# A change to a kernel

A Trainium2 kernel in raw Bass. Each change is traced through the code before it is run; then its result is given, and at the end why.

## The inputs

From the reference program:

~~~python
kernel_name = 'mk_adaln_ffn_d2_seqx_r4_e2e80c'
~~~

The reference program's inputs, by name, type and shape:

~~~text
x: float32 [32, 64, 1024]
cond_512: float32 [32, 128]
L0_cond_weights: float32 [4, 64, 64, 3]
L0_cond_biases: float32 [4, 64]
L0_cond_mod_w: float32 [4, 64, 128]
L0_cond_mod_b: float32 [4, 64]
L0_ffn_A: float32 [64, 16, 1024]
L0_ffn_B: float32 [64, 1024, 16]
L0_ffn_Wr: float32 [64, 1024]
L1_cond_weights: float32 [4, 64, 64, 3]
L1_cond_biases: float32 [4, 64]
L1_cond_mod_w: float32 [4, 64, 128]
L1_cond_mod_b: float32 [4, 64]
L1_ffn_qweight: int32 [128, 1024]
L1_ffn_scales: float32 [1024, 1]
L1_ffn_zeros: float32 [1024, 1]
L1_ffn_bias: float32 [1024]
~~~

## The kernel

This version passes the check below. Parts that the changes do not touch are left out, as marked.

~~~python
from contextlib import ExitStack
import numpy as np
import concourse.bass as bass
import concourse.mybir as mybir
F32 = mybir.dt.float32
F32R = mybir.dt.float32r
I32 = mybir.dt.int32
ALU = mybir.AluOpType
ACT = mybir.ActivationFunctionType
AX = mybir.AxisListType
class Buffers:
    pass
B, C, D = 32, 64, 1024
STYLE = 128
# ... lines 15 to 20 stand in the diff
TAPS = 3
LAYERS = 4
SCALE = 1.0 / float(np.sqrt(C * TAPS ** 2))
# ... lines 24 to 30 stand in the diff
            return outer.enter_context(nc.semaphore(name))
        def tensor(stack, name, shape, dt):
            return stack.enter_context(nc.sbuf_tensor(name, shape, dt))
        conv_ps = [outer.enter_context(nc.psum_tensor(f"conv_ps{i}", [P, 512], F32)) for i in range(2)]
        fold_ps = [outer.enter_context(nc.psum_tensor(f"fold_ps{i}", [P, 512], F32)) for i in range(2)]
# ... lines 36 to 46 stand in the diff
        scale1, bias1, scale2, scale3, bias4 = [tensor(outer, n, [P, B], F32) for n in ("scale1", "bias1", "scale2", "scale3", "bias4")]
        cond_edge = tensor(outer, "cond_edge", [P, 2, B], F32)
        x_in = [tensor(outer, f"x_in{a}", [P, D + 2], F32) for a in range(2)]
        x_scratch = nc.dram_tensor("x_after_first", [NPAIR, P, D], F32, kind="Internal").ap()
        S = Buffers()
        S.link = sem("link")
        S.small_loaded = sem("small_loaded")
        S.edges_clear = sem("edges_clear")
        S.edges_loaded = sem("edges_loaded")
        S.ident_ready = sem("ident_ready")
        S.style_turned = sem("style_turned")
        S.sums_ready = sem("sums_ready")
        S.sums_turned = sem("sums_turned")
        S.style_T_ready = sem("style_T_ready")
        S.style_done = sem("style_done")
        S.images_ready = sem("images_ready")
        S.images_turned = sem("images_turned")
        S.style_sq_ready = sem("style_sq_ready")
        S.squares_done = sem("squares_done")
        S.tables_ready = sem("tables_ready")
        S.inner_done = sem("inner_done")
        S.inner_ready = sem("inner_ready")
        S.tiles_hi = sem("tiles_hi")
        S.root_ready = sem("root_ready")
        S.tiles_ready = sem("tiles_ready")
        S.bias4_ready = sem("bias4_ready")
        S.edge_ready = sem("edge_ready")
        S.edge_done = sem("edge_done")
        S.edges_done = sem("edges_done")
        S.fold3_done = sem("fold3_done")
        S.fold_in_hi = sem("fold_in_hi")
        S.fold_in_ready = sem("fold_in_ready")
        S.fold3_ready = sem("fold3_ready")
# ... lines 80 to 85 stand in the diff
        S.xin_loaded1 = sem("xin_loaded1")
        S.layer1_done = sem("layer1_done")
        S.xin_hi = sem("xin_hi")
        S.xin_split = sem("xin_split")
        S.cond_ready = sem("cond_ready")
        S.layer1_scaled = sem("layer1_scaled")
        S.layer1_hi = sem("layer1_hi")
        S.layer1_ready = sem("layer1_ready")
        S.pads_ready = sem("pads_ready")
        S.turned = sem("turned")
        S.xt_hi = sem("xt_hi")
        S.xt_ready = sem("xt_ready")
        S.scored = sem("scored")
        S.x1_ready = sem("x1_ready")
        S.hidden_done = sem("hidden_done")
        S.gated = sem("gated")
        S.gated_turned = sem("gated_turned")
        S.hgt_ready = sem("hgt_ready")
        S.out_done = sem("out_done")
        S.top_max = sem("top_max")
        S.exp_ready = sem("exp_ready")
        S.hgt_hi = sem("hgt_hi")
        S.tail = sem("tail")
        S.res_loaded = sem("res_loaded")
        S.rowsum_done = sem("rowsum_done")
        S.rowsum_read = sem("rowsum_read")
        S.biased = sem("biased")
        S.y_ready = sem("y_ready")
        S.weights_lo = sem("weights_lo")
        S.router_loaded = sem("router_loaded")
        S.weights_turned = sem("weights_turned")
        S.x1_stored = sem("x1_stored")
# ... lines 118 to 123 stand in the diff
        S.nibble_ready = sem("nibble_ready")
        S.a_loaded = [sem(f"a_loaded{i}") for i in range(3)]
        S.b_loaded = [sem(f"b_loaded{i}") for i in range(3)]
        x_pairs = t["x"].rearrange("(p two) c d -> p (two c) d", two=2)
        out_pairs = t["out"].rearrange("(p two) c d -> p (two c) d", two=2)
        def low(out, whole, hi):
            return nc.vector.tensor_tensor(out, whole, hi.bitcast(F32), ALU.subtract)
# ... lines 131 to 135 left out
        def products(out, stationary, hi, lo, moving_hi, moving_lo):
            n = len(stationary)
            for i, w in enumerate(stationary):
                nc.tensor.matmul(out, hi[:, w, :], moving_hi(i), start=(i == 0), stop=False)
                nc.tensor.matmul(out, hi[:, w, :], moving_lo(i), start=False, stop=False)
                last = nc.tensor.matmul(out, lo[:, w, :], moving_hi(i), start=False, stop=(i == n - 1))
            return last
        def setup_buffers(stack, L):
            T = lambda n, s, d=F32: tensor(stack, f"L{L}_{n}", s, d)
# ... lines 145 to 186 left out
        def setup_tensor(pe, L, s):
# ... lines 188 to 204 left out
            for q in range(2):
                for f in range(2):
                    j = 2 - 2 * q + f
                    for i, ps in enumerate((conv_ps[0][:, 0:2 * P], conv_ps[0][:, 2 * P:4 * P])):
                        nc.tensor.transpose(ps[:, q * P + f * C:q * P + (f + 1) * C],
# ... lines 210 to 222 stand in the diff
            for l in range(LAYERS):
                last = nc.tensor.matmul(turn_ps[0][:, 256 + l * B:256 + (l + 1) * B], s.wsum_T[:, l].rearrange("i two o -> i (two o)"),
# ... lines 225 to 239 left out
            return w[:, tile, :].rearrange("p (f o) -> p f o", f=2)[:, halves, :]
# ... lines 241 to 247 stand in the diff
        def setup_scalar(act, L, s):
# ... lines 249 to 256 left out
            nc.scalar.activation(s.root[:, :], turn_ps[0][:, 256:256 + LAYERS * B], ACT.Sqrt, bias=eps_col[:, 0:1],
                                 scale=SCALE * SCALE).then_inc(S.root_ready, 1)
        def setup_vector(v, L, s):
# ... lines 260 to 290 left out
            V.tensor_tensor(s.up[C:P, 0:6, :], s.blur[2][C:P, 1:7, :], s.blur[2][C:P, 0:6, :], ALU.add).then_inc(S.images_ready, 1)
# ... lines 292 to 296 left out
            for l in range(LAYERS):
                last = V.tensor_scalar(style_tab[:, l, :], turn_ps[0][:, 64 + l * B:64 + (l + 1) * B], s.mod_b[:, l:l + 1], None, ALU.add)
# ... lines 299 to 305 stand in the diff
            v.wait_ge(S.root_ready, n)
            demod = demod_tab[:, :, :].rearrange("o l b -> o (l b)")
            V.tensor_scalar(s.var[:, :], turn_ps[0][:, 256:256 + LAYERS * B], SCALE * SCALE, EPS, ALU.mult, ALU.add)
# ... lines 309 to 331 left out
        def edge_tensor(pe, L, s):
            n = L + 1
            flat = lambda ap: ap.rearrange("p s j b -> p s (j b)")
            part = lambda w, k: (lambda i: flat(w[k][:, :, i:i + 3, :]))
            sides = lambda ps, j: ps[:, 0:2 * j * B].rearrange("p (s j) -> p s j", s=2)
            pe.wait_ge(S.tiles_ready, n)
            pe.wait_ge(S.edge_ready, 4 * L + 1)
            products(sides(prod_ps[0], 3), (0, 1), w1_hi, w1_lo, part(s.edge_hi, 0), part(s.edge_lo, 0)).then_inc(S.edge_done, 1)
# ... lines 340 to 346 stand in the diff
            pe.wait_ge(S.edge_ready, 4 * L + 4)
# ... lines 348 to 351 left out
        def edge_vector(v, L, s):
# ... lines 353 to 397 left out
            V.tensor_scalar(cond_edge[:, :, :], cond_edge[:, :, :], bias_tab[:, 3:4], None, ALU.add).then_inc(S.edges_done, 1)
        def at(tab, c, a, bufs):
            n = 2 * c + a - bufs.first_sample
            return tab[:, n:n + 1] if isinstance(n, int) else tab[:, bass.ds(n, 1)]
        def conv_buffers(stack, L):
            T = lambda n, s, d=F32R: tensor(stack, f"L{L}_{n}", s, d)
            b = Buffers()
# ... lines 405 to 460 stand in the diff
                v.wait_ge(S.layer1_done, 2 * c + a - 1)
            src = x_in[a][:, 0:D + 2].rearrange("p (j two) -> p two j", two=2)[:, 0, :]
            sc = at(style_tab[:, 0, :], c, a, bufs)
            nc.vector.tensor_scalar(bufs.x_hi[a][:, :], src, sc, None, ALU.mult).then_inc(S.xin_hi, 1)
            v.wait_ge(S.xin_hi, 2 * c + a + 1)
            nc.vector.scalar_tensor_tensor(out=bufs.x_lo[a][:, :], in0=src, scalar=sc, in1=bufs.x_hi[a][:, :].bitcast(F32),
                                           op0=ALU.mult, op1=ALU.subtract).then_inc(S.xin_split, 1)
        def pe_layer1(pe, c, a, bufs, first=False):
# ... lines 469 to 471 left out
            cut = lambda w: (lambda i: w[a][:, i:i + H])
            products(conv_ps[a][:, :], (0, 1), w1_hi, w1_lo, cut(bufs.x_hi), cut(bufs.x_lo)).then_inc(S.layer1_done, 1)
        def act_layer1(act, c, a, bufs):
            act.wait_ge(S.layer1_done, 2 * c + a + 1)
            act.nop(nofuse=True)
            ps, hi = conv_ps[a], bufs.h_hi[a]
            nc.scalar.activation(ps[:, :], ps[:, :], ACT.Identity, bias=at(bias1, c, a, bufs), scale=at(scale1, c, a, bufs)).then_inc(S.layer1_scaled, 1)
            act.wait_ge(S.layer1_scaled, 2 * c + a + 1)
            nc.scalar.activation(hi[0:C, 1:H + 1], ps[0:C, :], ACT.Identity)
            nc.scalar.activation(hi[C:P, 2:H + 2], ps[C:P, :], ACT.Identity).then_inc(S.layer1_hi, 1)
        def dve_layer1(v, c, a, bufs):
            v.wait_ge(S.layer1_hi, 2 * c + a + 1)
# ... lines 484 to 493 stand in the diff
            nc.scalar.activation(bufs.cond[:, a, 1:H - 1], conv_ps[a][:, 1:H - 1], ACT.Identity, bias=at(bias4, c, a, bufs),
                                 scale=at(demod_tab[:, LAYERS - 1, :], c, a, bufs))
            n = 2 * c + a - bufs.first_sample
            ends = cond_edge[:, :, n:n + 1] if isinstance(n, int) else cond_edge[:, :, bass.ds(n, 1)]
            nc.scalar.activation(bufs.cond[:, a, 0:H:H - 1], ends.rearrange("p s u -> p (s u)"), ACT.Identity).then_inc(S.cond_ready, 1)
        def dve_pads(v, bufs):
            for a in range(2):
                for w in (bufs.h_hi[a], bufs.h_lo[a]):
                    nc.vector.memset(w[0:C, 0:1].bitcast(F32), 0.0)
# ... lines 503 to 508 stand in the diff
                pe.wait_ge(S.cond_ready, 2 * f + a + 1)
# ... lines 510 to 513 left out
        def act_turn(act, f, bufs):
            for a in range(2):
                act.wait_ge(S.turned, 2 * f + a + 1)
                nc.scalar.activation(bufs.xt_hi[:, :, a * C:(a + 1) * C], turn_ps[a][:, :].rearrange("p (k o) -> p k o", k=KT),
                                     ACT.Identity).then_inc(S.xt_hi, 1)
        def dve_turn(v, f, bufs):
            for a in range(2):
                v.wait_ge(S.xt_hi, 2 * f + a + 1)
                low(bufs.xt_lo[:, :, a * C:(a + 1) * C], turn_ps[a][:, :].rearrange("p (k o) -> p k o", k=KT),
# ... lines 523 to 533 stand in the diff
            cols = slice(n * 512, (n + 1) * 512)
            for k in range(KT):
# ... lines 536 to 554 left out
        def act_exp(act, f, bufs):
            act.wait_ge(S.top_max, f + 1)
            nc.scalar.activation(bufs.gate_exp[:, :], bufs.scores[:, :], ACT.Exp, bias=bufs.neg_max[:, 0:1]).then_inc(S.exp_ready, 1)
# ... lines 558 to 564 stand in the diff
            V = nc.vector
            n = [0]
            def step(ins):
                n[0] += 1
# ... lines 569 to 576 stand in the diff
            step(V.max(bufs.top[:, 8:16], bufs.rest[:, :]))
            step(V.match_replace(bufs.rest2[:, :], bufs.top[:, 8:16], bufs.rest[:, :], LOWEST))
# ... lines 579 to 584 left out
        def dve_gate(v, f, n, bufs):
# ... lines 586 to 588 left out
            nc.vector.tensor_tensor(shape(bufs.gated[:, n * 512:(n + 1) * 512]), shape(prod_ps[n][:, :]),
                                    bufs.gate[:, experts].unsqueeze(2).broadcast_to([P, NE // 2, RANK]), ALU.mult).then_inc(S.gated, 1)
# ... lines 591 to 598 stand in the diff
                cols = slice(n * 512, (n + 1) * 512)
                v.wait_ge(S.out_done, 2 * f + n + 1)
# ... lines 601 to 613 stand in the diff
                nc.tensor.matmul(prod_ps[n][:, :], bufs.xt_hi[:, k, :], bufs.quant[:, k, cols], start=(k == 0), stop=False)
                last = nc.tensor.matmul(prod_ps[n][:, :], bufs.xt_lo[:, k, :], bufs.quant[:, k, cols], start=False, stop=(k == KT - 1))
            last.then_inc(S.out_done, 1)
        def dve_rowsum(v, f, bufs):
            v.wait_ge(S.rowsum_done, f - NPAIR + 1)
            nc.vector.tensor_scalar(bufs.neg_sum[:, :], turn_ps[0][:, 0:1], -1.0, None, ALU.mult).then_inc(S.rowsum_read, 1)
        def dve_second_residual(v, f, bufs):
# ... lines 621 to 627 left out
            for n in range(2):
                cols = slice(n * 512, (n + 1) * 512)
                v.wait_ge(S.out_done, 2 * f + n + 1)
                nc.vector.tensor_tensor(bufs.scaled[:, cols], prod_ps[n][:, :], bufs.scales[:, cols], ALU.mult).then_inc(S.x1_ready, 1)
            v.wait_ge(S.x1_ready, 2 * f + 3)
            nc.vector.tensor_tensor(bufs.res[:, :], bufs.res[:, :], bufs.scaled[:, :], ALU.add).then_inc(S.y_ready, 1)
# ... lines 634 to 640 stand in the diff
        buf0.neg_max, buf0.norm = T0("neg_max", [P, 1]), T0("norm", [P, 3])
        buf0.cond = T0("cond0", [P, 2, H])
        A_RING, B_RING = 3, 3
        SETUP_WORDS = 13300
        with ExitStack() as stage:
            a_nat = tensor(stage, "a_nat", [P, A_RING, D], F32)
            set0 = setup_buffers(stage, 0)
            used = 4 * (A_RING * D + SETUP_WORDS)
            tensor(stage, "gap", [P, 8 * KT * D - used], mybir.dt.uint8)
# ... lines 650 to 656 stand in the diff
        T1 = lambda n, s, d=F32: tensor(level1, n, s, d)
# ... lines 658 to 664 stand in the diff
        buf1.xt_hi, buf1.xt_lo = T1("xt_hi1", [P, KT, P], F32R), T1("xt_lo1", [P, KT, P], F32R)
# ... lines 666 to 669 left out
        FIRST_B = 1 + 2 * KT
        position = lambda k: slice(2 * P * (k // 2) + k % 2, 2 * P * (k // 2 + 1), 2)
# ... lines 672 to 678 stand in the diff
        def group_in(n):
# ... lines 680 to 698 left out
        def sp_load(sp, c, first):
            src = x_pairs if first else x_scratch
            for a in range(2):
                rows = src[c if first else c - NPAIR, a * C:(a + 1) * C, :]
# ... lines 703 to 705 left out
        block = outer.enter_context(nc.Block())
        @block.sync
        def _(sp):
# ... lines 709 to 729 left out
            for dst, src in ((buf1.scales, t["L1_ffn_scales"].rearrange("o u -> u o")), (buf1.zeros, t["L1_ffn_zeros"].rearrange("o u -> u o")),
                             (buf1.bias, t["L1_ffn_bias"].rearrange("(u o) -> u o", u=1))):
                sp.dma_start(dst[:, :], src.broadcast_to([P, D])).then_inc(S.consts_loaded, 16)
# ... lines 733 to 736 left out
        def _(pool):
            nc.gpsimd.memset(ident[:, :], 0.0).then_inc(S.ident_clear, 1)
            nc.gpsimd.memset(eps_col[:, :], EPS).then_inc(S.ident_ready, 1)
# ... lines 740 to 745 stand in the diff
                pool.wait_ge(S.x1_ready, 2 * i + 3)
                pool.dma_start(x_scratch[i], buf0.res[:, :]).then_inc(S.x1_stored, 16)
                pool.wait_ge(S.x1_stored, 16 * i + 16)
                pool.dma_start(buf0.res[:, :], x_pairs[i + 1]).then_inc(S.res_loaded, 16)
            pool.wait_ge(S.x1_ready, 2 * NPAIR + 1)
            pool.dma_start(x_scratch[NPAIR - 1], buf0.res[:, :]).then_inc(S.x1_stored, 16)
            pool.wait_ge(S.x1_stored, 16 * NPAIR)
# ... lines 753 to 765 left out
            pool.dma_start(out_pairs[NPAIR - 1], buf1.res[:, :]).then_inc(S.y_stored, 16)
            pool.wait_ge(S.y_stored, 16 * NPAIR)
        @block.tensor
        def _(pe):
            def first_pair(L, s, bufs):
                c = L * NPAIR
                setup_tensor(pe, L, s)
# ... lines 773 to 807 stand in the diff
            pe.wait_ge(S.x1_ready, 2 * NPAIR + 1)
            first_pair(1, set1, buf1)
            pe.wait_ge(S.quant_ready, 1)
            with pe.Fori(NPAIR, 2 * NPAIR - 1) as i:
                c = i + 1
                pe_layer1(pe, c, 0, buf1)
# ... lines 814 to 833 stand in the diff
            def first_pair(L, s, bufs):
                c = L * NPAIR
# ... lines 836 to 846 stand in the diff
                    act_cond(act, c, a, bufs)
            first_pair(0, set0, buf0)
            for n in range(len(GROUPS)):
                act.wait_ge(S.weights_turned, n + 1)
                nc.scalar.activation(group_out(n, True), group_in(n), ACT.Identity).then_inc(S.weights_hi, 1)
# ... lines 852 to 887 stand in the diff
        @block.vector
# ... lines 889 to 932 stand in the diff
            dve_gate(v, f, 0, buf0)
            dve_gate(v, f, 1, buf0)
            dve_gated_turn(v, f, buf0)
# ... lines 936 to 942 stand in the diff
                nc.vector.tensor_scalar(n[:, :], packed[:, :], 4 * k, 15, ALU.logical_shift_right, ALU.bitwise_and).then_inc(S.nibble_ready, 1)
                v.wait_ge(S.nibble_ready, k + 1)
# ... lines 945 to 967 stand in the diff
# ... lines 968 to 979 left out
~~~

## The check

Each version is built for the chip and then run in the instruction-level simulator with its race detector on. The run must end, and the outputs must be finite and agree with the reference within bounds. A version can fail by a data race, a semaphore race, a deadlock, NaN or inf, wrong values, a read of memory that it has not written, or a refusal by the build. The simulator fills memory that was never written with NaN and refuses most reads of bytes that still belong to an earlier tile. The race detector takes semaphore waits and drains, with what follows from them, as order. Queue order serves between TensorE's matmuls and transposes, except in the row-tile case below; on another engine it does not order a compute instruction's write after an earlier compute instruction's read, whatever the distance. It also counts as data races, when nothing orders them, two engines on one PSUM bank and 32-partition quadrant, reads included; two matmuls from different row tiles of one tiling mode into one bank and quadrant; and two Pool instructions in which different Q7 cores both read or both write the same 16 partitions, the cores being counted from each operand's start partition. A wait on an engine's compute instruction covers its earlier compute instructions. Most reads of SBUF or PSUM bytes last written under another tensor's name are refused, padding included.

## Change 1, to the kernel above

~~~diff
--- before.py
+++ after.py
@@ -15,6 +15,7 @@
 P = 128
 NPAIR = B // 2
 H = D // 2
+DOWN_PAIRS, R_PAIRS, E_PAIRS = 3, 4, 4
 NE, RANK = 64, 16
 KR = NE * RANK
 KT = D // P
@@ -24,7 +25,6 @@
 EPS = 1e-8
 LORA_SCALE = 2.0
 LOWEST = -3.0e38
-PACK = 8
 def program(nc, t):
     with ExitStack() as outer:
         def sem(name):
@@ -36,11 +36,12 @@
         prod_ps = [outer.enter_context(nc.psum_tensor(f"prod_ps{i}", [P, 512], F32)) for i in range(2)]
         turn_ps = [outer.enter_context(nc.psum_tensor(f"turn_ps{i}", [P, 512], F32)) for i in range(2)]
         ident = tensor(outer, "ident", [P, P], F32)
+        spread = tensor(outer, "spread", [P, 3, C], F32)
         eps_col = tensor(outer, "eps_col", [P, 1], F32)
         w1_hi, w1_lo = tensor(outer, "w1_hi", [P, 2, P], F32R), tensor(outer, "w1_lo", [P, 2, P], F32R)
         fold3_hi, fold3_lo = tensor(outer, "fold3_hi", [P, 2, P], F32R), tensor(outer, "fold3_lo", [P, 2, P], F32R)
-        fold2_hi, fold2_lo = tensor(outer, "fold2_hi", [P, 4, P], F32R), tensor(outer, "fold2_lo", [P, 4, P], F32R)
-        down_T = tensor(outer, "down_T", [P, 4 * C], F32)
+        fold2_hi, fold2_lo = tensor(outer, "fold2_hi", [P, 5, P], F32R), tensor(outer, "fold2_lo", [P, 5, P], F32R)
+        down_T = tensor(outer, "down_T", [P, DOWN_PAIRS, C], F32)
         style_tab = tensor(outer, "style_tab", [P, LAYERS, B], F32)
         demod_tab = tensor(outer, "demod_tab", [P, LAYERS, B], F32)
         bias_tab = tensor(outer, "bias_tab", [P, LAYERS], F32)
@@ -80,6 +81,10 @@
         S.fold2_done = sem("fold2_done")
         S.fold3_hi = sem("fold3_hi")
         S.fold2_ready = sem("fold2_ready")
+        S.fold2_lo = sem("fold2_lo")
+        S.partial_scores = sem("partial_scores")
+        S.parts_copied = sem("parts_copied")
+        S.sums_reduced = sem("sums_reduced")
         S.cond_done = sem("cond_done")
         S.fold2_hi = sem("fold2_hi")
         S.xin_loaded0 = sem("xin_loaded0")
@@ -118,6 +123,7 @@
         S.quant_loaded = sem("quant_loaded")
         S.consts_loaded = sem("consts_loaded")
         S.ident_clear = sem("ident_clear")
+        S.spread_ready = sem("spread_ready")
         S.y_stored = sem("y_stored")
         S.quant_ready = sem("quant_ready")
         S.weights_hi = sem("weights_hi")
@@ -210,13 +216,15 @@
                                             s.same[i][:, j:j + 2, :].rearrange("o j i -> o (j i)"), ident[0:C, 0:C])
             for q in range(4):
                 for f in range(2):
-                    j = 2 * q + 2 * f
-                    nc.tensor.transpose(conv_ps[1][:, q * P + f * C:q * P + (f + 1) * C],
-                                        s.up[0:C, j:j + 2, :].rearrange("o j i -> o (j i)"), ident[0:C, 0:C])
                     j = 2 + 2 * q - 2 * f
                     nc.tensor.transpose(fold_ps[0][:, q * P + f * C:q * P + (f + 1) * C],
                                         s.down[:, j:j + 2, :].rearrange("o j i -> o (j i)"), ident[0:C, 0:C])
-                j = 7 - 2 * q
+            for q in range(5):
+                out = conv_ps[1][:, q * P:(q + 1) * P] if q < 4 else fold_ps[1][:, 2 * P:3 * P]
+                for f, j in enumerate((max(2 * q - 1, 0), min(2 * q + 1, 8))):
+                    nc.tensor.transpose(out[:, f * C:(f + 1) * C], s.up[0:C, j:j + 2, :].rearrange("o j i -> o (j i)"), ident[0:C, 0:C])
+            for q in range(DOWN_PAIRS):
+                j = 2 + 2 * (DOWN_PAIRS - 1 - q)
                 last = nc.tensor.transpose(fold_ps[1][:, q * C:(q + 1) * C], s.down[:, j:j + 2, :].rearrange("o j i -> o (j i)"), ident[0:C, 0:C])
             last.then_inc(S.images_turned, 1)
             pe.wait_ge(S.style_sq_ready, n)
@@ -241,7 +249,7 @@
         def turned_parts(s, hi):
             flat = lambda w: w.rearrange("p q m -> p (q m)")
             w1, f2, f3, w = (w1_hi, fold2_hi, fold3_hi, s.w_hi) if hi else (w1_lo, fold2_lo, fold3_lo, s.w_lo)
-            pairs = [(flat(w1[:, :, :]), conv_ps[0][:, 0:2 * P]), (flat(f2[:, :, :]), conv_ps[1][:, :]),
+            pairs = [(flat(w1[:, :, :]), conv_ps[0][:, 0:2 * P]), (flat(f2[:, 0:4, :]), conv_ps[1][:, :]), (f2[:, 4, :], fold_ps[1][:, 2 * P:3 * P]),
                      (flat(f3[:, :, :]), s.same3[:, :, :].rearrange("p j i -> p (j i)")),
                      (flat(w[:, 0:2, :]), conv_ps[0][:, 2 * P:4 * P]), (flat(w[:, 2:6, :]), fold_ps[0][:, :])]
             return pairs + [(up_part(w, i), s.up[:, UP_PARTS[i][2], :]) for i in range(len(UP_PARTS))]
@@ -299,7 +307,7 @@
             link(v, last)
             V.tensor_tensor(s.style_sq[:, :, :], style_tab[:, :, :], style_tab[:, :, :], ALU.mult).then_inc(S.style_sq_ready, 1)
             v.wait_ge(S.tiles_hi, n)
-            V.tensor_copy(down_T[:, :], fold_ps[1][:, 0:4 * C])
+            V.tensor_copy(down_T[:, :, :].rearrange("p q i -> p (q i)"), fold_ps[1][:, 0:DOWN_PAIRS * C])
             for (out, whole), (hi, _) in zip(turned_parts(s, False), turned_parts(s, True)):
                 last = low(out, whole, hi)
             last.then_inc(S.tiles_ready, 1)
@@ -340,7 +348,7 @@
             pe.wait_ge(S.edge_ready, 4 * L + 2)
             two = lambda w: (lambda i: flat(w[1][:, :, i:i + 2, :]))
             for m in range(2):
-                last = products(sides(prod_ps[m], 2), (6 + 0 + 2 * m, 7 + 2 * m), s.w_hi, s.w_lo, two(s.edge_hi), two(s.edge_lo))
+                last = products(sides(prod_ps[m], 2), (6 + 2 * m, 7 + 2 * m), s.w_hi, s.w_lo, two(s.edge_hi), two(s.edge_lo))
             last.then_inc(S.edge_done, 1)
             pe.wait_ge(S.edge_ready, 4 * L + 3)
             products(sides(prod_ps[0], 3), (0, 1), s.w_hi, s.w_lo, part(s.edge_hi, 2), part(s.edge_lo, 2)).then_inc(S.edge_done, 1)
@@ -405,56 +413,77 @@
             b.first_sample = B * L
             b.x_hi, b.x_lo = [T(f"x_hi{a}", [P, H + 1]) for a in range(2)], [T(f"x_lo{a}", [P, H + 1]) for a in range(2)]
             b.h_hi, b.h_lo = [T(f"h_hi{a}", [P, H + 3]) for a in range(2)], [T(f"h_lo{a}", [P, H + 3]) for a in range(2)]
-            b.v_hi, b.v_lo = T("v_hi", [P, 4 * C]), T("v_lo", [P, 4 * C])
-            b.r_hi, b.r_lo = T("r_hi", [P, 5 * C]), T("r_lo", [P, 5 * C])
-            b.e_hi, b.e_lo = [T(f"e_hi{a}", [P, 4, P]) for a in range(2)], [T(f"e_lo{a}", [P, 4, P]) for a in range(2)]
+            b.v_hi, b.v_lo = T("v_hi", [P, DOWN_PAIRS, 2, C]), T("v_lo", [P, DOWN_PAIRS, 2, C])
+            b.r_hi, b.r_lo = T("r_hi", [P, R_PAIRS, 2, C]), T("r_lo", [P, R_PAIRS, 2, C])
+            b.e_hi, b.e_lo = T("e_hi", [P, E_PAIRS, 2, P]), T("e_lo", [P, E_PAIRS, 2, P])
             return b
-        def act_fold_start(act, c, a, bufs, first=False):
+        def act_fold_start(act, c, bufs, first=False):
             if not first:
-                act.wait_ge(S.fold3_done, 2 * c + a)
+                act.wait_ge(S.fold3_done, c)
                 act.nop(nofuse=True)
-            nc.scalar.activation(bufs.v_hi[:, :], down_T[:, :], ACT.Identity, scale=at(scale3, c, a, bufs)).then_inc(S.fold_in_hi, 1)
-        def dve_fold_start(v, c, a, bufs):
-            v.wait_ge(S.fold_in_hi, 2 * c + a + 1)
-            nc.vector.scalar_tensor_tensor(out=bufs.v_lo[:, :], in0=down_T[:, :], scalar=at(scale3, c, a, bufs), in1=bufs.v_hi[:, :].bitcast(F32),
-                                           op0=ALU.mult, op1=ALU.subtract).then_inc(S.fold_in_ready, 1)
-        def pe_fold3(pe, c, a, bufs, first=False):
-            pe.wait_ge(S.fold_in_ready, 2 * c + a + 1)
+            for a in range(2):
+                nc.scalar.activation(bufs.v_hi[:, :, a, :], down_T[:, :, :], ACT.Identity, scale=at(scale3, c, a, bufs)).then_inc(S.fold_in_hi, 1)
+        def dve_fold_start(v, c, bufs):
+            for a in range(2):
+                v.wait_ge(S.fold_in_hi, 2 * c + a + 1)
+                nc.vector.scalar_tensor_tensor(out=bufs.v_lo[:, :, a, :], in0=down_T[:, :, :], scalar=at(scale3, c, a, bufs),
+                                               in1=bufs.v_hi[:, :, a, :].bitcast(F32), op0=ALU.mult, op1=ALU.subtract).then_inc(S.fold_in_ready, 1)
+        def pe_fold3(pe, c, bufs, first=False):
+            pe.wait_ge(S.fold_in_ready, 2 * c + 2)
             if not first:
-                pe.wait_ge(S.fold3_ready, 2 * c + a)
-            for n, (tile, at_col) in enumerate(((0, C), (1, 0))):
-                out = fold_ps[0][:, at_col:at_col + 4 * C]
-                for i, (w, v) in enumerate(((fold3_hi, bufs.v_hi), (fold3_hi, bufs.v_lo), (fold3_lo, bufs.v_hi))):
-                    last = nc.tensor.matmul(out, w[:, tile, :], v[:, :], start=(n == 0 and i == 0), stop=(n == 1 and i == 2), skip_group_check=True)
+                pe.wait_ge(S.fold3_ready, 2 * c)
+            flat = lambda w: w[:, :, :, :].rearrange("p q a i -> p (q a i)")
+            hi, lo = flat(bufs.v_hi), flat(bufs.v_lo)
+            for n, first_block in enumerate((1, 0)):
+                out = fold_ps[0][:, first_block * P:(first_block + DOWN_PAIRS) * P]
+                for i, (w, v) in enumerate(((fold3_hi, hi), (fold3_hi, lo), (fold3_lo, hi))):
+                    last = nc.tensor.matmul(out, w[:, n, :], v, start=(n == 0 and i == 0), stop=(n == 1 and i == 2), skip_group_check=True)
             last.then_inc(S.fold3_done, 1)
-        def act_fold3(act, c, a, bufs, first=False):
-            act.wait_ge(S.fold3_done, 2 * c + a + 1)
+        def fold3_out(a):
+            return fold_ps[0][:, :].rearrange("p (m a i) -> p m a i", m=R_PAIRS, a=2)[:, :, a, :]
+        def act_fold3(act, c, bufs, first=False):
+            act.wait_ge(S.fold3_done, c + 1)
             if not first:
-                act.wait_ge(S.fold2_done, 2 * c + a)
+                act.wait_ge(S.fold2_done, c)
             act.nop(nofuse=True)
-            nc.scalar.activation(bufs.r_hi[:, :], fold_ps[0][:, 0:5 * C], ACT.Identity, scale=at(scale2, c, a, bufs)).then_inc(S.fold3_hi, 1)
-        def dve_fold3(v, c, a, bufs):
-            v.wait_ge(S.fold3_hi, 2 * c + a + 1)
-            nc.vector.scalar_tensor_tensor(out=bufs.r_lo[:, :], in0=fold_ps[0][:, 0:5 * C], scalar=at(scale2, c, a, bufs), in1=bufs.r_hi[:, :].bitcast(F32),
-                                           op0=ALU.mult, op1=ALU.subtract).then_inc(S.fold3_ready, 1)
-        def pe_fold2(pe, c, a, bufs, first=False):
-            pe.wait_ge(S.fold3_ready, 2 * c + a + 1)
+            for a in range(2):
+                nc.scalar.activation(bufs.r_hi[:, :, a, :], fold3_out(a), ACT.Identity, scale=at(scale2, c, a, bufs)).then_inc(S.fold3_hi, 1)
+        def dve_fold3(v, c, bufs):
+            for a in range(2):
+                v.wait_ge(S.fold3_hi, 2 * c + a + 1)
+                nc.vector.scalar_tensor_tensor(out=bufs.r_lo[:, :, a, :], in0=fold3_out(a), scalar=at(scale2, c, a, bufs),
+                                               in1=bufs.r_hi[:, :, a, :].bitcast(F32), op0=ALU.mult, op1=ALU.subtract).then_inc(S.fold3_ready, 1)
+        FOLD2 = [(0, 0, 0), (2, 0, 1), (4, 0, 2), (1, 1, 1), (3, 1, 2)]
+        def pe_fold2(pe, c, bufs, first=False):
+            pe.wait_ge(S.fold3_ready, 2 * c + 2)
             if not first:
-                pe.wait_ge(S.fold2_ready, 2 * c + a)
-            for n in range(4):
-                out = fold_ps[1][:, n * C:(n + 5) * C]
+                pe.wait_ge(S.fold2_hi, 2 * c)
+                pe.wait_ge(S.fold2_ready, c)
+            for n, (tile, m, block) in enumerate(FOLD2):
+                out = fold_ps[1][:, block * P:(block + 2) * P]
                 for i, (w, r) in enumerate(((fold2_hi, bufs.r_hi), (fold2_hi, bufs.r_lo), (fold2_lo, bufs.r_hi))):
-                    last = nc.tensor.matmul(out, w[:, n, :], r[:, :], start=(n == 0 and i == 0), stop=(n == 3 and i == 2), skip_group_check=True)
+                    last = nc.tensor.matmul(out, w[:, tile, :], r[:, m:R_PAIRS:2, :, :], start=(n == 0 and i == 0),
+                                            stop=(n == len(FOLD2) - 1 and i == 2), skip_group_check=True)
             last.then_inc(S.fold2_done, 1)
-        def act_fold2(act, c, a, bufs, first=False):
-            act.wait_ge(S.fold2_done, 2 * c + a + 1)
+        def act_fold2(act, c, bufs, first=False):
+            act.wait_ge(S.fold2_done, c + 1)
             if not first:
-                act.wait_ge(S.cond_done, 2 * c + a - 1)
-            nc.scalar.activation(bufs.e_hi[a][:, :, :].rearrange("p q m -> p (q m)"), fold_ps[1][:, :], ACT.Identity).then_inc(S.fold2_hi, 1)
-        def dve_fold2(v, c, a, bufs):
-            v.wait_ge(S.fold2_hi, 2 * c + a + 1)
-            flat = lambda w: w[a][:, :, :].rearrange("p q m -> p (q m)")
-            low(flat(bufs.e_lo), fold_ps[1][:, :], flat(bufs.e_hi)).then_inc(S.fold2_ready, 1)
+                act.wait_ge(S.cond_done, 2 * c)
+            flat = lambda ap: ap.rearrange("p q a m -> p (q a) m")
+            blocks = fold_ps[1][:, :].rearrange("p (q o) -> p q o", o=C)
+            hi = bufs.e_hi
+            nc.scalar.activation(flat(hi[:, :, :, 0:C]), blocks, ACT.Identity).then_inc(S.fold2_hi, 1)
+            nc.scalar.activation(flat(hi[0:C, :, :, C:P]), blocks[C:P], ACT.Identity)
+            nc.scalar.activation(flat(hi[C:P, 0:E_PAIRS - 1, :, C:P]), blocks[0:C, 2:2 * E_PAIRS], ACT.Identity).then_inc(S.fold2_hi, 1)
+        def dve_fold2(v, c, bufs):
+            flat = lambda ap: ap.rearrange("p q a m -> p (q a) m")
+            blocks = fold_ps[1][:, :].rearrange("p (q o) -> p q o", o=C)
+            v.wait_ge(S.fold2_hi, 2 * c + 1)
+            lo = bufs.e_lo
+            low(flat(lo[:, :, :, 0:C]), blocks, flat(bufs.e_hi[:, :, :, 0:C])).then_inc(S.fold2_lo, 1)
+            v.wait_ge(S.fold2_lo, c + 1)
+            nc.vector.tensor_copy(flat(lo[0:C, :, :, C:P]), flat(lo[C:P, :, :, 0:C]).bitcast(F32))
+            nc.vector.tensor_copy(flat(lo[C:P, 0:E_PAIRS - 1, :, C:P]), flat(lo[0:C, 1:E_PAIRS, :, 0:C]).bitcast(F32)).then_inc(S.fold2_ready, 1)
         def dve_split(v, c, a, bufs, first=False):
             v.wait_ge((S.xin_loaded0, S.xin_loaded1)[a], 32 * (c + 1))
             if not first:
@@ -484,10 +513,12 @@
             low(bufs.h_lo[a][0:C, 1:H + 1], conv_ps[a][0:C, :], bufs.h_hi[a][0:C, 1:H + 1])
             low(bufs.h_lo[a][C:P, 2:H + 2], conv_ps[a][C:P, :], bufs.h_hi[a][C:P, 2:H + 2]).then_inc(S.layer1_ready, 1)
         def pe_cond(pe, c, a, bufs):
-            pe.wait_ge(S.fold2_ready, 2 * c + a + 1)
+            if a == 0:
+                pe.wait_ge(S.fold2_hi, 2 * c + 2)
+                pe.wait_ge(S.fold2_ready, c + 1)
             pe.wait_ge(S.layer1_ready, 2 * c + a + 1)
             cut = lambda w: (lambda q: w[a][:, q:q + H])
-            products(conv_ps[a][:, :], (3, 2, 1, 0), bufs.e_hi[a], bufs.e_lo[a], cut(bufs.h_hi), cut(bufs.h_lo)).then_inc(S.cond_done, 1)
+            products(conv_ps[a][:, :], (3, 2, 1, 0), bufs.e_hi[:, :, a, :], bufs.e_lo[:, :, a, :], cut(bufs.h_hi), cut(bufs.h_lo)).then_inc(S.cond_done, 1)
         def act_cond(act, c, a, bufs):
             act.wait_ge(S.cond_done, 2 * c + a + 1)
             act.nop(nofuse=True)
@@ -503,6 +534,8 @@
                     nc.vector.memset(w[0:C, H + 1:H + 3].bitcast(F32), 0.0)
                     nc.vector.memset(w[C:P, 0:2].bitcast(F32), 0.0)
                     last = nc.vector.memset(w[C:P, H + 2:H + 3].bitcast(F32), 0.0)
+            for w in (bufs.e_hi, bufs.e_lo):
+                last = nc.vector.memset(w[C:P, E_PAIRS - 1, :, C:P].bitcast(F32), 0.0)
             last.then_inc(S.pads_ready, 1)
         def pe_turn(pe, f, bufs, packed):
             for a in range(2):
@@ -523,11 +556,17 @@
                     bufs.xt_hi[:, :, a * C:(a + 1) * C]).then_inc(S.xt_ready, 1)
         def pe_scores(pe, f, bufs):
             pe.wait_ge(S.xt_ready, 2 * f + 2)
-            for part, (xt, wr) in enumerate(((bufs.xt_hi, bufs.wr_hi), (bufs.xt_hi, bufs.wr_lo), (bufs.xt_lo, bufs.wr_hi))):
-                for k in range(KT):
-                    last = nc.tensor.matmul(turn_ps[0][:, 0:NE], xt[:, k, :], wr[:, k, :],
-                                            start=(part == 0 and k == 0), stop=(part == 2 and k == KT - 1))
-            last.then_inc(S.scored, 1)
+            for k in range(KT):
+                last = nc.tensor.matmul(turn_ps[0][:, 0:2 * P], bufs.wr[:, k, :], bufs.xt[:, k, :, :], start=(k == 0), stop=(k == KT - 1))
+            last.then_inc(S.partial_scores, 1)
+        def act_scores(act, f, bufs):
+            act.wait_ge(S.partial_scores, f + 1)
+            act.wait_ge(S.scored, f + 1)
+            nc.scalar.activation(bufs.score_parts[:, :], turn_ps[0][:, 0:2 * P], ACT.Identity).then_inc(S.parts_copied, 1)
+        def pe_score_sum(pe, f, bufs):
+            pe.wait_ge(S.parts_copied, f + 1)
+            nc.tensor.matmul(turn_ps[1][:, 0:NE], bufs.score_parts[:, 0:P], spread[:, 1, :], start=True, stop=False)
+            nc.tensor.matmul(turn_ps[1][:, 0:NE], bufs.score_parts[0:NE, P:2 * P], spread[0:NE, 1, :], start=False, stop=True).then_inc(S.scored, 1)
         def pe_hidden(pe, f, n, bufs):
             if n == 0:
                 pe.wait_ge(S.x1_ready, 2 * f + 1)
@@ -558,7 +597,7 @@
         def act_gated_turn(act, f, bufs):
             for n in range(2):
                 act.wait_ge(S.gated_turned, 2 * f + n + 1)
-                nc.scalar.activation(bufs.xt_hi[:, 4 * n:4 * n + 4, :].rearrange("p k o -> p (k o)"), turn_ps[n][:, :],
+                nc.scalar.activation(bufs.xt_hi[:, 4 * n:4 * n + 4, :], turn_ps[n][:, :].rearrange("p (k o) -> p k o", k=4),
                                      ACT.Identity).then_inc(S.hgt_hi, 1)
         TOP_STEPS = 9
         def dve_route(v, f, bufs):
@@ -569,8 +608,8 @@
                 ins.then_inc(S.tail, 1)
                 v.wait_ge(S.tail, TOP_STEPS * f + n[0])
                 v.nop(nofuse=True)
-            v.wait_ge(S.scored, f + 1)
-            step(V.tensor_copy(bufs.scores[:, :], turn_ps[0][:, 0:NE]))
+            v.wait_ge(S.scored, f + 2)
+            step(V.tensor_copy(bufs.scores[:, :], turn_ps[1][:, 0:NE]))
             step(V.max(bufs.top[:, 0:8], bufs.scores[:, :]))
             V.tensor_scalar(bufs.neg_max[:, :], bufs.top[:, 0:1], -1.0, None, ALU.mult).then_inc(S.top_max, 1)
             step(V.match_replace(bufs.rest[:, :], bufs.top[:, 0:8], bufs.scores[:, :], LOWEST))
@@ -591,8 +630,8 @@
         def dve_gated_turn(v, f, bufs):
             for n in range(2):
                 v.wait_ge(S.hgt_hi, 2 * f + n + 1)
-                low(bufs.xt_lo[:, 4 * n:4 * n + 4, :].rearrange("p k o -> p (k o)"), turn_ps[n][:, :],
-                    bufs.xt_hi[:, 4 * n:4 * n + 4, :].rearrange("p k o -> p (k o)")).then_inc(S.hgt_ready, 1)
+                low(bufs.xt_lo[:, 4 * n:4 * n + 4, :], turn_ps[n][:, :].rearrange("p (k o) -> p k o", k=4),
+                    bufs.xt_hi[:, 4 * n:4 * n + 4, :]).then_inc(S.hgt_ready, 1)
         def dve_first_residual(v, f, bufs):
             v.wait_ge(S.res_loaded, 16 * (f + 1))
             for n in range(2):
@@ -601,13 +640,17 @@
                 nc.vector.scalar_tensor_tensor(out=bufs.res[:, cols], in0=prod_ps[n][:, :], scalar=bufs.norm[:, 2:3], in1=bufs.res[:, cols],
                                                op0=ALU.mult, op1=ALU.add).then_inc(S.x1_ready, 1)
         def pe_rowsum(pe, f, bufs):
-            pe.wait_ge(S.xt_ready, 2 * f + 2)
-            for i, xt in enumerate((bufs.xt_hi, bufs.xt_lo)):
-                for k in range(KT):
-                    last = nc.tensor.matmul(turn_ps[0][:, 0:2], xt[:, k, :], bufs.ones[:, :], start=(i + k == 0), stop=(i == 1 and k == KT - 1))
+            pe.wait_ge(S.sums_reduced, f - NPAIR + 1)
+            for a in range(2):
+                to_rows = spread[:, 1 - a:3 - a, :].rearrange("p t o -> p (t o)")
+                last = nc.tensor.matmul(turn_ps[0][:, 0:1], to_rows, bufs.sums[:, a:a + 1], start=(a == 0), stop=(a == 1))
             last.then_inc(S.rowsum_done, 1)
+        def dve_reduce(v, f, bufs):
+            v.wait_ge(S.cond_ready, 2 * f + 2)
+            nc.vector.tensor_reduce(bufs.sums[:, :], bufs.cond[:, :, :], AX.X, ALU.add).then_inc(S.sums_reduced, 1)
         def pe_quant(pe, f, n, bufs):
             if n == 0:
+                pe.wait_ge(S.xt_ready, 2 * f + 2)
                 pe.wait_ge(S.x1_ready, 2 * f + 1)
             cols = slice(n * 512, (n + 1) * 512)
             for k in range(KT):
@@ -634,7 +677,7 @@
         level0 = ExitStack()
         buf0 = conv_buffers(level0, 0)
         T0 = lambda n, s, d=F32: tensor(level0, n, s, d)
-        buf0.wr_hi, buf0.wr_lo = T0("wr_hi", [P, KT, NE], F32R), T0("wr_lo", [P, KT, NE], F32R)
+        buf0.wr = T0("wr", [P, KT, 2 * NE], F32R)
         buf0.a_hi, buf0.a_lo = T0("a_hi", [P, KT, KR], F32R), T0("a_lo", [P, KT, KR], F32R)
         buf0.scores, buf0.rest, buf0.rest2, buf0.chosen = T0("scores", [P, NE]), T0("rest", [P, NE]), T0("rest2", [P, NE]), T0("chosen", [P, NE])
         buf0.gate_exp, buf0.gate, buf0.top = T0("gate_exp", [P, NE]), T0("gate", [P, NE]), T0("top", [P, 2 * 8])
@@ -650,7 +693,9 @@
             b_nat = tensor(stage, "b_nat", [P, B_RING, KT, P], F32)
             wr_nat = tensor(stage, "wr_nat", [NE, D], F32)
         buf0.b_hi, buf0.b_lo = T0("b_hi", [P, KT, D], F32R), T0("b_lo", [P, KT, D], F32R)
-        buf0.xt_hi, buf0.xt_lo, buf0.res = T0("xt_hi0", [P, KT, P], F32R), T0("xt_lo0", [P, KT, P], F32R), T0("res0", [P, D])
+        buf0.xt, buf0.res = T0("xt0", [P, KT, 2, P], F32R), T0("res0", [P, D])
+        buf0.xt_hi, buf0.xt_lo = buf0.xt[:, :, 0, :], buf0.xt[:, :, 1, :]
+        buf0.score_parts = T0("score_parts", [P, 2 * P])
         buf0.gated = buf0.cond[:, :, :].rearrange("p a h -> p (a h)")
         level0.close()
         level1 = ExitStack()
@@ -658,7 +703,7 @@
         buf1 = conv_buffers(level1, 1)
         set1 = setup_buffers(level1, 1)
         packed, nibble = T1("packed", [P, D], I32), [T1(f"nibble{i}", [P, D], I32) for i in range(2)]
-        buf1.ones, buf1.neg_sum = T1("ones", [P, 2], F32R), T1("neg_sum", [P, 1])
+        buf1.sums, buf1.neg_sum = T1("sums", [P, 2]), T1("neg_sum", [P, 1])
         buf1.quant = T1("quant", [P, KT, D], F32R)
         buf1.scales, buf1.zeros, buf1.bias = T1("scales", [P, D]), T1("zeros", [P, D]), T1("bias", [P, D])
         buf1.scaled, buf1.cond, buf1.res = T1("scaled", [P, D]), T1("cond1", [P, 2, H]), T1("res1", [P, D])
@@ -672,7 +717,7 @@
         def group_out(n, hi):
             kind, g, h = GROUPS[n]
             if kind == "r":
-                return (buf0.wr_hi if hi else buf0.wr_lo)[:, :, :]
+                return buf0.wr[:, :, 0:NE] if hi else buf0.wr[:, :, NE:2 * NE]
             if kind == "a":
                 return (buf0.a_hi if hi else buf0.a_lo)[:, 4 * h:4 * h + 4, g * P:(g + 1) * P]
             return (buf0.b_hi if hi else buf0.b_lo)[:, g, h * 512:(h + 1) * 512]
@@ -740,6 +785,11 @@
             pool.wait_ge(S.ident_clear, 1)
             nc.gpsimd.affine_select(out=ident[:, :], in_=ident[:, :], compare_op=ALU.not_equal, fill=1.0, base=0,
                                     pattern=[[-1, P]], channel_multiplier=1).then_inc(S.ident_ready, 1)
+            nc.gpsimd.memset(spread[:, :, :], 0.0).then_inc(S.ident_clear, 1)
+            pool.wait_ge(S.ident_clear, 2)
+            pool.wait_ge(S.ident_ready, 2)
+            for rows in (slice(0, C), slice(C, P)):
+                nc.gpsimd.tensor_copy(spread[rows, 1, :], ident[rows, rows]).then_inc(S.spread_ready, 1)
             pool.wait_ge(S.weights_turned, len(GROUPS))
             pool.dma_start(buf0.res[:, :], x_pairs[0]).then_inc(S.res_loaded, 16)
             with pool.Fori(0, NPAIR - 1) as i:
@@ -773,35 +823,36 @@
                 inner_tensor(pe, L, s)
                 edge_tensor(pe, L, s)
                 pe.wait_ge(S.tiles_ready, L + 1)
+                pe_fold3(pe, c, bufs, c == 0)
                 for a in range(2):
-                    pe_fold3(pe, c, a, bufs, c + a == 0)
                     pe_layer1(pe, c, a, bufs, c == 0)
-                    pe_fold2(pe, c, a, bufs, c + a == 0)
+                pe_fold2(pe, c, bufs, c == 0)
                 for a in range(2):
                     pe_cond(pe, c, a, bufs)
             first_pair(0, set0, buf0)
             pe_turn_weights(pe)
             pe.wait_ge(S.weights_lo, len(GROUPS))
+            pe.wait_ge(S.spread_ready, 2)
             with pe.Fori(0, NPAIR - 1) as i:
                 c = i + 1
                 pe_layer1(pe, c, 0, buf0)
                 pe_turn(pe, i, buf0, False)
                 pe_layer1(pe, c, 1, buf0)
-                pe_fold3(pe, c, 0, buf0)
+                pe_fold3(pe, c, buf0)
                 pe_scores(pe, i, buf0)
                 pe_hidden(pe, i, 0, buf0)
-                pe_fold2(pe, c, 0, buf0)
-                pe_fold3(pe, c, 1, buf0)
+                pe_score_sum(pe, i, buf0)
+                pe_fold2(pe, c, buf0)
                 pe_hidden(pe, i, 1, buf0)
-                pe_fold2(pe, c, 1, buf0)
+                pe_cond(pe, c, 0, buf0)
                 pe_gated_turn(pe, i, buf0)
-                pe_cond(pe, c, 0, buf0)
                 pe_cond(pe, c, 1, buf0)
                 pe_adapter_out(pe, i, buf0)
             f = NPAIR - 1
             pe_turn(pe, f, buf0, False)
             pe_scores(pe, f, buf0)
             pe_hidden(pe, f, 0, buf0)
+            pe_score_sum(pe, f, buf0)
             pe_hidden(pe, f, 1, buf0)
             pe_gated_turn(pe, f, buf0)
             pe_adapter_out(pe, f, buf0)
@@ -814,20 +865,18 @@
                 pe.wait_ge(S.rowsum_read, i - NPAIR + 1)
                 pe_turn(pe, i, buf1, True)
                 pe_layer1(pe, c, 1, buf1)
-                pe_fold3(pe, c, 0, buf1)
+                pe_fold3(pe, c, buf1)
+                pe_quant(pe, i, 0, buf1)
                 pe_rowsum(pe, i, buf1)
-                pe_quant(pe, i, 0, buf1)
-                pe_fold2(pe, c, 0, buf1)
-                pe_fold3(pe, c, 1, buf1)
+                pe_fold2(pe, c, buf1)
                 pe_quant(pe, i, 1, buf1)
-                pe_fold2(pe, c, 1, buf1)
                 pe_cond(pe, c, 0, buf1)
                 pe_cond(pe, c, 1, buf1)
             f = 2 * NPAIR - 1
             pe.wait_ge(S.rowsum_read, NPAIR)
             pe_turn(pe, f, buf1, True)
+            pe_quant(pe, f, 0, buf1)
             pe_rowsum(pe, f, buf1)
-            pe_quant(pe, f, 0, buf1)
             pe_quant(pe, f, 1, buf1)
         @block.scalar
         def _(act):
@@ -836,11 +885,11 @@
                 setup_scalar(act, L, s)
                 act.wait_ge(S.tables_ready, L + 1)
                 act.wait_ge(S.tiles_ready, L + 1)
+                act_fold_start(act, c, bufs, c == 0)
+                act_fold3(act, c, bufs, c == 0)
                 for a in range(2):
-                    act_fold_start(act, c, a, bufs, c + a == 0)
-                    act_fold3(act, c, a, bufs, c + a == 0)
                     act_layer1(act, c, a, bufs)
-                    act_fold2(act, c, a, bufs, c == 0)
+                act_fold2(act, c, bufs, c == 0)
                 act.wait_ge(S.bias4_ready, L + 1)
                 act.wait_ge(S.edges_done, L + 1)
                 for a in range(2):
@@ -852,36 +901,32 @@
             nc.scalar.preload_act_table(ACT.Exp)
             with act.Fori(0, NPAIR - 1) as i:
                 c = i + 1
-                act_fold_start(act, c, 0, buf0)
+                act_fold_start(act, c, buf0)
                 act_turn(act, i, buf0)
                 act_layer1(act, c, 0, buf0)
                 act_layer1(act, c, 1, buf0)
-                act_fold3(act, c, 0, buf0)
-                act_fold_start(act, c, 1, buf0)
+                act_fold3(act, c, buf0)
+                act_scores(act, i, buf0)
                 act_exp(act, i, buf0)
-                act_fold2(act, c, 0, buf0)
-                act_fold3(act, c, 1, buf0)
-                act_fold2(act, c, 1, buf0)
+                act_fold2(act, c, buf0)
                 act_gated_turn(act, i, buf0)
                 act_cond(act, c, 0, buf0)
                 act_cond(act, c, 1, buf0)
             f = NPAIR - 1
             act_turn(act, f, buf0)
+            act_scores(act, f, buf0)
             act_exp(act, f, buf0)
             act_gated_turn(act, f, buf0)
             first_pair(1, set1, buf1)
             nc.scalar.preload_act_table(ACT.Identity)
             with act.Fori(NPAIR, 2 * NPAIR - 1) as i:
                 c = i + 1
-                act_fold_start(act, c, 0, buf1)
+                act_fold_start(act, c, buf1)
                 act_turn(act, i, buf1)
                 act_layer1(act, c, 0, buf1)
                 act_layer1(act, c, 1, buf1)
-                act_fold3(act, c, 0, buf1)
-                act_fold_start(act, c, 1, buf1)
-                act_fold2(act, c, 0, buf1)
-                act_fold3(act, c, 1, buf1)
-                act_fold2(act, c, 1, buf1)
+                act_fold3(act, c, buf1)
+                act_fold2(act, c, buf1)
                 act_cond(act, c, 0, buf1)
                 act_cond(act, c, 1, buf1)
             act_turn(act, 2 * NPAIR - 1, buf1)
@@ -889,44 +934,48 @@
         def _(v):
             v.sem_inc(S.x1_ready, 1)
             v.sem_inc(S.rowsum_read, 1)
+            v.sem_inc(S.scored, 1)
             for a in range(2):
                 nc.vector.memset(x_in[a][0:C, D:D + 1], 0.0)
                 nc.vector.memset(x_in[a][C:P, 0:1], 0.0)
+            def split(c, bufs, first=False):
+                for a in range(2):
+                    dve_split(v, c, a, bufs, first)
             def first_pair(L, s, bufs):
                 c = L * NPAIR
                 dve_pads(v, bufs)
                 setup_vector(v, L, s)
                 inner_vector(v, L, s)
                 edge_vector(v, L, s)
+                split(c, bufs, c == 0)
+                dve_fold_start(v, c, bufs)
+                dve_fold3(v, c, bufs)
                 for a in range(2):
-                    dve_split(v, c, a, bufs, c == 0)
-                for a in range(2):
-                    dve_fold_start(v, c, a, bufs)
-                    dve_fold3(v, c, a, bufs)
                     dve_layer1(v, c, a, bufs)
-                    dve_fold2(v, c, a, bufs)
+                dve_fold2(v, c, bufs)
+                split(c + 1, bufs)
             first_pair(0, set0, buf0)
             for n in range(len(GROUPS)):
                 v.wait_ge(S.weights_hi, n + 1)
                 low(group_out(n, False), group_in(n), group_out(n, True)).then_inc(S.weights_lo, 1)
-            with v.Fori(0, NPAIR - 1) as i:
+            def first_step(i, last):
                 c = i + 1
-                dve_split(v, c, 0, buf0)
-                dve_split(v, c, 1, buf0)
-                dve_fold_start(v, c, 0, buf0)
+                dve_fold_start(v, c, buf0)
                 dve_turn(v, i, buf0)
                 dve_layer1(v, c, 0, buf0)
                 dve_layer1(v, c, 1, buf0)
-                dve_fold3(v, c, 0, buf0)
-                dve_fold_start(v, c, 1, buf0)
+                dve_fold3(v, c, buf0)
                 dve_route(v, i, buf0)
                 dve_gate(v, i, 0, buf0)
-                dve_fold2(v, c, 0, buf0)
-                dve_fold3(v, c, 1, buf0)
+                dve_fold2(v, c, buf0)
                 dve_gate(v, i, 1, buf0)
-                dve_fold2(v, c, 1, buf0)
                 dve_gated_turn(v, i, buf0)
+                if not last:
+                    split(c + 1, buf0)
                 dve_first_residual(v, i, buf0)
+            with v.Fori(0, NPAIR - 2) as i:
+                first_step(i, False)
+            first_step(NPAIR - 2, True)
             f = NPAIR - 1
             dve_turn(v, f, buf0)
             dve_route(v, f, buf0)
@@ -936,7 +985,6 @@
             dve_first_residual(v, f, buf0)
             v.wait_ge(S.x1_stored, 16 * NPAIR)
             first_pair(1, set1, buf1)
-            nc.vector.memset(buf1.ones[:, :].bitcast(F32), 1.0)
             v.wait_ge(S.quant_loaded, 16)
             for k in range(KT):
                 n = nibble[k % 2]
@@ -945,23 +993,25 @@
                 last = nc.vector.tensor_copy(buf1.quant[:, k, :], n[:, :])
             last.then_inc(S.quant_ready, 1)
             v.wait_ge(S.consts_loaded, 16 * 3)
-            with v.Fori(NPAIR, 2 * NPAIR - 1) as i:
+            def second_step(i, last):
                 c = i + 1
-                dve_split(v, c, 0, buf1)
-                dve_split(v, c, 1, buf1)
-                dve_fold_start(v, c, 0, buf1)
+                dve_fold_start(v, c, buf1)
                 dve_turn(v, i, buf1)
+                dve_reduce(v, i, buf1)
                 dve_layer1(v, c, 0, buf1)
                 dve_layer1(v, c, 1, buf1)
-                dve_fold3(v, c, 0, buf1)
-                dve_fold_start(v, c, 1, buf1)
+                dve_fold3(v, c, buf1)
+                if not last:
+                    split(c + 1, buf1)
                 dve_rowsum(v, i, buf1)
-                dve_fold2(v, c, 0, buf1)
-                dve_fold3(v, c, 1, buf1)
-                dve_fold2(v, c, 1, buf1)
+                dve_fold2(v, c, buf1)
                 dve_second_residual(v, i, buf1)
+            with v.Fori(NPAIR, 2 * NPAIR - 2) as i:
+                second_step(i, False)
+            second_step(2 * NPAIR - 2, True)
             f = 2 * NPAIR - 1
             dve_turn(v, f, buf1)
+            dve_reduce(v, f, buf1)
             dve_rowsum(v, f, buf1)
             dve_second_residual(v, f, buf1)
 def kernel(**inputs):
~~~

### Trace

1. Diff in order.
 - Constants DOWN_PAIRS, R_PAIRS and E_PAIRS are added; PACK is removed.
 - `spread` [P,3,C] is new, fold2 tiles go from 4 to 5, and down_T becomes [P,3,C].
 - New semaphores: fold2_lo, partial_scores, parts_copied, sums_reduced, spread_ready.
 - Setup transposes: up pairs move to odd starts and down pairs to even ones; the fifth tile goes to fold_ps[1] columns 256:384.
 - turned_parts and the down_T copy follow; `6 + 0 + 2 * m` loses only its zero.
 - v, r and e buffers now hold both samples; fold3 and fold2 run once per pair; act_fold2 becomes three activations, dve_fold2 one subtract and two copies.
 - pe_cond waits change; a memset of the e corner is added.
 - The scores go through turn_ps[0], score_parts, then turn_ps[1].
 - Gated-turn views are reshaped.
 - Rowsum goes through a DVE reduce and `spread`.
 - wr and xt are merged; Pool fills `spread`.
 - The PE, ACT and DVE schedules are reordered, with split moved one pair ahead and the last trip peeled.

2. Do the new tiles still compose the same kernel? Down pairs start at j=6,4,2. Up starts are (0,1),(1,3),(3,5),(5,7),(7,8). Taking taps 2..7 as the nonzero ones, pairs (0,1) and (8,9) are zero, so tile t holds [W_t, W_(t+1)]. FOLD2 places tile t times r_m at block (t+m)/2: (0;0,2), (2;0,2), (4;0,2), (1;1,3), (3;1,3). Every pair of a tile t and an r_m with an even sum occurs once. The up start drops by one and so does the down start; they enter with opposite sign, so the offset is unchanged. Where the zero taps are written is left out, so this rests on that assumption.

3. Are the accumulation flags right in one bank? In fold3, n=0 starts with columns 128:512, and n=1 writes 0:384 without start. The Trainium skill's PSUM page says the starting matmul clears the whole bank's bits, so 0:128 is first overwritten and 128:384 added to. FOLD2 starts on 0:256; later tiles open 256:384 and 384:512 the same way. Both outputs end at column 512, inside one bank.

4. Fold3 ordering. act_fold_start waits `S.fold3_done, c` before it rewrites v. pe_fold3 waits fold_in_ready 2c+2 and, past the first pair, fold3_ready 2c. With c=1 that is 2, both DVE reads of pair 0. ACT's two reads of fold_ps[0] raise fold3_hi to 2c+1 and then 2c+2. DVE's a=0 read waits only for 2c+1. Is ACT's a=1 read of that bank then still open? Nothing shown holds DVE back from its a=0 read until fold3_hi reaches 2c+2. Both are reads, but the check counts reads by two engines on one bank and quadrant.

5. Follow that to the instructions. ACT: `nc.scalar.activation(bufs.r_hi[:, :, a, :], fold3_out(a), ...).then_inc(S.fold3_hi, 1)` for a=0, then a=1. DVE: `v.wait_ge(S.fold3_hi, 2 * c + a + 1)`, then scalar_tensor_tensor with `in0=fold3_out(a)`. At c=0, DVE passes at fold3_hi=1, after ACT's a=0 instruction. ACT's a=1 instruction has no wait between it and a=0. `fold3_out` is a view of fold_ps[0], [P,512] fp32: one 2 KiB bank, all four quadrants. ACT's a=1 read and DVE's a=0 read are therefore unordered on one bank. Different columns do not help: the PSUM page says ACT and DVE reads at disjoint columns of one bank and quadrant still collide. In the old form a single ACT read preceded the single DVE read, behind its increment.

6. Does first_pair supply some other order? In ACT, `act_fold3(act, c, bufs, c == 0)` issues both activations before layer1. In DVE, `dve_fold_start` ends with a=1 before `dve_fold3`; its waits concern fold_in_hi, which ACT raised before fold3. No edge runs from ACT's a=1 fold3 read to DVE's a=0, nor from DVE's a=0 read back to ACT's a=1. The suspicion stands, and it arises on the first pair.

7. The same question for fold2. act_fold2 raises fold2_hi after its first activation, then reads `blocks[C:P]` and `blocks[0:C, 2:2 * E_PAIRS]` from fold_ps[1]. dve_fold2 waits `S.fold2_hi, 2 * c + 1` and `low(...)` reads all of `blocks`. At c=0 the wait is met at 1, while activations two and three are unordered with the DVE read. That is a second collision of the same kind, on all quadrants. The copies after it read only e_lo and are covered by fold2_lo. PE's refill is safe: it waits for fold2_hi 2c and fold2_ready c.

8. Scores. turn_ps[0] rows 0:64 hold the hi weights and rows 64:128 the lo weights; columns 0:128 hold xt_hi and 128:256 xt_lo. The two matmuls with `spread[:, 1, :]` sum hi·hi, lo·hi and hi·lo. `scored` starts at 1 by sem_inc; act_scores waits f+1, PE raises it to f+2, and dve_route waits f+2. PE's first increment follows parts_copied, which follows ACT's wait for 1, so the levels are unambiguous. turn_ps[1] was last read under xt_ready 2f+2, which PE waited for in pe_scores. The bank is clear.

9. `spread`: memset, then `pool.wait_ge(S.ident_clear, 2)`, then copies of the two diagonal blocks of `ident` after ident_ready 2. PE waits spread_ready 2 before the loop. Blocks 0 and 2 stay zero, so rowsum's slices `1 - a:3 - a` give [I|I-stack] moved to sample a's columns. That closes.

10. Rowsum: the reduce writes sums after cond_ready 2f+2; PE waits sums_reduced f-NPAIR+1; the next reduce follows dve_rowsum, which waited rowsum_done. cond is rewritten only after PE's cond for c, issued after the rowsum. It closes.

11. Split counts: first_pair does c=0 and 1; the loop i=0..13 does 2..15; the peeled trip does none. The second half does 16, 17, then 18..31. Each waits layer1_done for the previous pair. Whether SP loads pair 1 before it waits on the weight ring is decided in left-out lines, so nothing is concluded there.

12. Operands: the new PSUM accesses belong to PE, ACT and DVE only, and Pool touches SBUF alone. Buffer growth is a few KiB, and the total cannot be formed from what is printed.

13. Weighing. The unordered ACT and DVE reads of fold_ps[0] come first, in the first pair, on every schedule the waits allow; those of fold_ps[1] follow. Neither is ordered by any printed wait, and the bank rule counts reads. The hidden SP order and unseen builder shape rules are lesser doubts. The forecast is a data race by PSUM bank conflict.

Verdict before the run: it fails with a data race (chance of passing: 5 in 100).

### Result

The version failed with a data race.

~~~text
PsumBankConflict: PSUM bank conflict (core 0): DVE READ(fold_ps0) and the earlier Activation READ(fold_ps0) both use PSUM bank 2, partitions 0-31, and nothing orders them: the earlier instruction is Activation instruction #17 and engine DVE is only synchronized with Activation instructions through #16.
Prior Instruction I-1422 : ACT Activation out=[dt.float32r@L0_r_hi_set+64:[[512, 128], [128, 4], [1, 64]]] in=[dt.float32@fold_ps0_set+64:[[512, 128], [128, 4], [1, 64]], 0, dt.float32@scale2_set+1:[[32, 128], [1, 1]], 0] func=ActivationFunctionType.Identity  update:S[fold3_hi]++1
Current Instruction I-1999 : DVE TensorScalarPtr wait:S[fold3_hi]>=1 out=[dt.float32r@L0_r_lo_set:[[512, 128], [128, 4], [1, 64]]] in=[dt.float32@fold_ps0_set:[[512, 128], [128, 4], [1, 64]], dt.float32@scale2_set:[[32, 128], [1, 1]], dt.float32@L0_r_hi_set:[[512, 128], [128, 4], [1, 64]]] op0=AluOpType.mult reverse0=False op1=AluOpType.subtract reverse1=False apply_transpose=False is_tensor_scalar_addr=False is_scalar_tensor_tensor=True is_tensor_tensor_scan=False negate_second_output=False  update:S[fold3_ready]++1
~~~

## Trying a fix

Steps 4 to 6 found this: Activation #17, I-1422, reads `fold_ps0` at +64 and raises `fold3_hi` to 2, while I-1999 waits for 1, which covers only #16. Step 7 names its twin on `fold_ps[1]`. Each DVE wait must cover ACT's last read, `2 * c + 2`.

~~~diff
--- before.py
+++ after.py
@@ -451,5 +451,5 @@
         def dve_fold3(v, c, bufs):
             for a in range(2):
-                v.wait_ge(S.fold3_hi, 2 * c + a + 1)
+                v.wait_ge(S.fold3_hi, 2 * c + 2)
                 nc.vector.scalar_tensor_tensor(out=bufs.r_lo[:, :, a, :], in0=fold3_out(a), scalar=at(scale2, c, a, bufs),
                                                in1=bufs.r_hi[:, :, a, :].bitcast(F32), op0=ALU.mult, op1=ALU.subtract).then_inc(S.fold3_ready, 1)
@@ -479,5 +479,5 @@
             flat = lambda ap: ap.rearrange("p q a m -> p (q a) m")
             blocks = fold_ps[1][:, :].rearrange("p (q o) -> p q o", o=C)
-            v.wait_ge(S.fold2_hi, 2 * c + 1)
+            v.wait_ge(S.fold2_hi, 2 * c + 2)
             lo = bufs.e_lo
             low(flat(lo[:, :, :, 0:C]), blocks, flat(bufs.e_hi[:, :, :, 0:C])).then_inc(S.fold2_lo, 1)
~~~

ACT raises each semaphore twice per pair without waiting for DVE in between, so both counts are reached and every ACT read of the bank ends before DVE reads. PE's refills already wait for DVE's last read. No space or increment changes. The main remaining risk is a fault hidden behind this one: `split(c + 1, bufs)` ahead of the weight groups needs pair 1 loaded, and the loading order is left out. A pass is more likely than not. Chance of passing: 73 in 100.

The patched version deadlocked.

~~~text
DeadlockException: Deadlock detected!
simulate(): machine quiescent with 25 timeline(s) still parked — deadlock:
  core 0 I-1458: parked on SemWait { wait: SyncWait { sync_type: semaphore, id: 168, ant_name: Some("weights_turned"), wait_mode: sem_ge_imm, wait_value: Some(5), wait_reg: None }, receive_overhead_ns: 8 }
  core 0 I-1460: parked on DeviceAcquire { device: Engine { engine: Activation, component: WAIT_STAGE }, role: OTHER, parts: DeviceParts { mask: 65535, mode: 0 } }
  core 0 I-1462: parked on DeviceAcquire { device: Engine { engine: Activation, component: WAIT_STAGE }, role: OTHER, parts: DeviceParts { mask: 65535, mode: 0 } }
  core 0 I-1464: parked on DeviceAcquire { device: Engine { engine: Activation, component: WAIT_STAGE }, role: OTHER, parts: DeviceParts { mask: 65535, mode: 0 } }
[cut]
~~~

### A second try, on top of the first

The first fault is gone; the first try's cause was right, and another fault that it hid now shows. The message is cut after four of 25 parked timelines. Activation's I-1458 waits for `weights_turned` 5, the wait of `act.wait_ge(S.weights_turned, n + 1)` at n = 4. The change put `split(c + 1, bufs)` into DVE's `first_pair`, ahead of the `weights_lo` increments. With c = 0 it waits for `xin_loaded0` and `xin_loaded1` at 64, the loads of pair 1. SP likely issues these behind the weight ring, whose reuse likely needs PE's turns, and those likely wait for `weights_lo`: a cycle. The repair tried here subtracts the weight groups before it splits pair 1. Pair 17 likewise went ahead of the quantized weights, so both splits move to just before their loops, where the old order had them.

~~~diff
--- before.py
+++ after.py
@@ -954,9 +954,9 @@
                     dve_layer1(v, c, a, bufs)
                 dve_fold2(v, c, bufs)
-                split(c + 1, bufs)
             first_pair(0, set0, buf0)
             for n in range(len(GROUPS)):
                 v.wait_ge(S.weights_hi, n + 1)
                 low(group_out(n, False), group_in(n), group_out(n, True)).then_inc(S.weights_lo, 1)
+            split(1, buf0)
             def first_step(i, last):
                 c = i + 1
@@ -994,4 +994,5 @@
             last.then_inc(S.quant_ready, 1)
             v.wait_ge(S.consts_loaded, 16 * 3)
+            split(NPAIR + 1, buf1)
             def second_step(i, last):
                 c = i + 1
~~~

DVE now reaches the weight groups without needing pair 1, which breaks the cycle. Pairs 0 to 15 and 16 to 31 are still split once each, in order, so the counts hold, and the loops keep the splits moved one pair ahead. No buffer grows. The remaining risks are a load in the left-out SP lines that waits for something later in the trip, and a data race or wrong values past the point reached so far. A pass is likely. Chance of passing: 80 in 100.

The patched version passed the check.

The pass shows the data race and the deadlock gone, on the simulator and not on a chip. The patch cures both: DVE reads each bank after ACT's last read, giving up the overlap with ACT's later activations. The `fold_ps[1]` wait and the move of pair 17's split were tested by no run alone. SP's load order was guessed, and the line for I-1458 names no engine. Pairs 1 and 17 lose their early split.

## Why change 1 failed

The deciding rule is the check's own: reads by two engines on one PSUM bank and 32-partition quadrant count, whichever columns they take.

In the earlier kernel, sample 1's ACT read waited for fold3_done of sample 1. PE raised that only after waiting for fold3_ready, which DVE's read of sample 0 raised, so the two reads were chained.

A chip can be harmed: the PSUM page of the Trainium skill reports that a ScalarE read against a VectorE read of one bank and quadrant, disjoint columns included, raised the collision error on 20 of 20 executes and mostly returned wrong data when they overlapped. This kernel on a chip was not run.

The second fault follows another rule: an in-order engine must not wait for a load that itself depends on that engine's later work. Before the change, DVE did the weight groups' subtractions before its first wait for pair 1. That SP's load depended on them rests on left-out lines, but the move of the splits let the run end.

The trace in hindsight. The forecast was right. Step 5 decided it, setting DVE's wait of 1 at c=0 against ACT's second, unwaited read; step 6 rightly found no other edge. Step 7's second pair, on fold_ps[1], was reported by no run, since the first try mended both waits at once; the patched version keeps ACT's three reads of that bank and lets DVE start after the last. Step 11 left open whether SP loads pair 1 before it waits on the weight ring. The deadlock and the pass after the splits were moved fit a load that comes later, though the lines stay unseen. Step 2's assumption about zero taps stays unseen too; the pass agrees with it.

To carry over. When one PSUM bank comes to hold two samples and an engine reads it in two instructions, check that each read of the other engine is ordered before or after each of them, by a wait or a chain of waits, because column slices of one bank and quadrant do not separate ScalarE from VectorE. When a step that waits for a load is moved earlier in an engine's queue, check that the load does not depend on work now queued behind it.
